# A change to a kernel

A Trainium2 kernel in Tile for eight cores. Each change is traced through the code before it is run; then its result is given, and at the end why.

## The inputs

From the reference program:

~~~python
kernel_name = 'mk_xattn_ffn_d1_seqx_r4_626ebd'
~~~

The reference program's inputs, by name, type and shape, before any split over the cores:

~~~text
x: bfloat16 [2, 512, 512]
ctx_512: bfloat16 [2, 1024, 128]
L0_xattn_Wq: bfloat16 [2048, 512]
L0_xattn_w_kc_q: bfloat16 [16, 128, 384]
L0_xattn_w_kc_kv: bfloat16 [16, 128, 128]
L0_xattn_W_qr: bfloat16 [16, 384, 64]
L0_xattn_W_kr: bfloat16 [16, 128, 64]
L0_xattn_Wo: bfloat16 [512, 2048]
L0_ffn_gate_w: bfloat16 [2048, 512]
L0_ffn_gate_b: bfloat16 [2048]
L0_ffn_val_w: bfloat16 [2048, 512]
L0_ffn_val_b: bfloat16 [2048]
L0_ffn_out_w: bfloat16 [512, 2048]
L0_ffn_out_b: bfloat16 [512]
~~~

## The kernel

This version passes the check below. Parts that the changes do not touch are left out, as marked.

~~~python
import ml_dtypes
import numpy as np
import concourse.bass as bass
import concourse.tile as tile
from concourse import mybir
from concourse.libnrt import PhysicalAddress, logical_to_physical_core_id
from concourse.kernels.custom_comms.operand import get_peer_info
BF = mybir.dt.bfloat16
F8 = mybir.dt.float8e4
F32 = mybir.dt.float32
OP = mybir.AluOpType
AF = mybir.ActivationFunctionType
AX = mybir.AxisListType
ET = mybir.EngineType
HS = ("core_b", "hbm")
ALL = ("core_a", "core_b", "hbm")
ZLO = 1e-20
ZHI = 1e30
GE = (ET.PE, ET.DVE, ET.Activation, ET.Pool, ET.SP)
MAGIC = 12582912.0
GROUP = [list(range(8))]
def input_shard_spec():
# ... lines 23 to 35 left out
def _q_tables():
    inv = (1.0 / 10000.0 ** (np.arange(0, 384, 2, dtype=np.float32) / np.float32(384))).astype(np.float32)
    f = np.arange(512, dtype=np.float32)[:, None] * inv[None, :]
    sin = np.repeat(np.sin(f), 2, axis=-1).T
    cos = np.repeat(np.cos(f), 2, axis=-1).T
    sp = np.concatenate([sin[192:], -sin[:192]], axis=0)
    t = np.stack([cos.reshape(3, 128, 512), sp.reshape(3, 128, 512)])
    return np.ascontiguousarray(t.transpose(2, 1, 0, 3)).astype(ml_dtypes.bfloat16)
def _kv_tables():
    inv = (1.0 / 10000.0 ** (np.arange(0, 128, 2, dtype=np.float32) / np.float32(128))).astype(np.float32)
    f = np.arange(1024, dtype=np.float32)[:, None] * inv[None, :]
    sin = np.repeat(np.sin(f), 2, axis=-1)
    cos = np.repeat(np.cos(f), 2, axis=-1)
    sg = np.concatenate([-sin[:, :64], sin[:, 64:]], axis=1)
    t = np.stack([cos, sg]).reshape(2, 128, 8, 128)
    return np.ascontiguousarray(t.transpose(1, 0, 2, 3)).astype(ml_dtypes.bfloat16)
def _route(arm, r):
    lg = arm.logical - arm.logical % 8 + r
    pa = PhysicalAddress.from_phys(logical_to_physical_core_id(lg, arm.node_id_4), node_id=arm.node_id_4)
    return get_peer_info(arm.pa, pa)
def _some_engines(mask, n, start):
    bits = [i for i in range(16) if mask >> i & 1]
    return sum(1 << bits[(start + k) % len(bits)] for k in range(n))
def kernel(tc: tile.TileContext, ins: dict, outs: list) -> None:
    nc = tc.nc
    V, A, T, G, SP = nc.vector, nc.scalar, nc.tensor, nc.gpsimd, nc.sync
# ... lines 62 to 65 left out
    with (
        tc.tile_pool(name="w", bufs=1) as W,
        tc.tile_pool(name="work", bufs=2) as K,
        tc.tile_pool(name="ptp", bufs=4) as PTP,
        tc.tile_pool(name="ps_s", bufs=3, space=bass.MemoryType.PSUM) as PS,
        tc.tile_pool(name="ps_a", bufs=1, space=bass.MemoryType.PSUM) as PA,
        tc.tile_pool(name="ps_c", bufs=3, space=bass.MemoryType.PSUM) as PC,
        tc.manual_schedule(engines={ET.PE, ET.DVE, ET.Activation, ET.SP, ET.Pool}),
    ):
        xt = W.tile([128, 4, 512], BF, name="xt", tag="e6")
        xr = ins["x"][0, :, :].rearrange("(t p) d -> p t d", p=128)
        ident = W.tile([128, 128], BF, name="ident")
        wq = W.tile([128, 4, 512], BF, name="wq", tag="e7")
        wqs = ins["L0_xattn_Wq"][:, :].rearrange("(h p) d -> p h d", p=128)
        wqr = W.tile([128, 4, 3, 64], BF, name="wqr")
        wkr = W.tile([128, 4, 64], BF, name="wkr")
        wkcq = W.tile([128, 4, 384], BF, name="wkcq")
        wkcqs = ins["L0_xattn_w_kc_q"][:, :, :].rearrange("h k q -> k h q")
        ctx = W.tile([128, 8, 128], BF, name="ctx")
        kvtab = W.tile([128, 2, 8, 128], BF, name="kvtab_s", tag="e8")
        qtab = W.tile([128, 3, 2, 512], BF, name="qtab_s", tag="e1")
        SP.dma_start(out=xt[:, 0, :], in_=xr[:, 0, :])
        A.dma_start(out=xt[:, 1, :], in_=xr[:, 1, :])
        SP.dma_start(out=wq[:, 0, :], in_=wqs[:, 0, :])
        A.dma_start(out=ident[:], in_=ident_d[:])
        SP.dma_start(out=xt[:, 2, :], in_=xr[:, 2, :])
        A.dma_start(out=xt[:, 3, :], in_=xr[:, 3, :])
# ... lines 93 to 101 left out
        wgv = W.tile([128, 2, 2, 512], BF, name="wgv", tag="e2")
        for i, n in enumerate(("L0_ffn_gate_w", "L0_ffn_val_w")):
            SP.dma_start(out=wgv[:, i, :, :], in_=ins[n][:, :].rearrange("(j p) d -> p j d", p=128))
        wout = W.tile([128, 4, 256], BF, name="wout")
        SP.dma_start(out=wout[:], in_=ins["L0_ffn_out_w"][:, :].rearrange("(o p) h -> p o h", p=128))
        wkv = W.tile([128, 4, 128], BF, name="wkv")
        SP.dma_start(out=wkv[:], in_=ins["L0_xattn_w_kc_kv"][:, :, :].rearrange("h k d -> k h d"))
        wo = W.tile([128, 4, 512], BF, name="wo")
# ... lines 110 to 112 left out
        xown = W.tile([128, 512], BF, name="xown")
        SP.dma_start(out=xown[:], in_=ins["x"][0, bass.ds(grp * 128, 128), :])
        gbr = W.tile([2, 2048], BF, name="gbr")
        vb = W.tile([128, 2048], BF, name="vb")
        ob = W.tile([128, 512], BF, name="ob")
# ... lines 118 to 120 left out
        negh = W.tile([128, 4], F32, name="negh")
        V.memset(negh[:], -0.5)
        onesf = W.tile([128, 128], F32, name="onesf")
        V.memset(onesf[:], 1.0)
        c128 = W.tile([128, 1], F32, name="c128")
        V.memset(c128[:], 128.0)
        wz = W.tile([128, 512], BF, name="wz")
        V.memset(wz[:], 0.0)
        kvr = W.tile([128, 8, 136], BF, name="kvr")
        G.memset(kvr[:, :, 128:129], 1.0)
        dum = W.tile([128, 1], F32, name="dum")
        A.activation(out=dum[:], in_=negh[:, 0:1], func=AF.Exp)
        def psc(dt=F32):
            return PC.tile([128, 512] if dt == F32 else [128, 1024], dt, tag="c", name="psc")
        def warm(n, m=512, pool=None):
            if pool is None:
                wp = PA.tile([128, 512], F32, tag="av", name="wp")
            else:
                wp = PS.tile([128, 512], F32, tag="sc", name="wp")
            for _ in range(n):
                T.matmul(wp[:, 0:m], lhsT=wz[:, 0:128], rhs=wz[:, 0:m], start=True, stop=True)
        def a4(ap, a=4):
            return ap.rearrange("p (a b) -> p a b", a=a)
        def ecopy(eng, dst, srct):
            if eng is A:
                A.copy(out=dst, in_=srct)
            else:
                V.tensor_copy(out=dst, in_=srct)
        wqc = W.tile([128, 4, 512], BF, name="wqc", tag="e5")
        wqm = W.tile([128, 4], F32, name="wqm")
        wqT = W.tile([128, 4, 512], BF, name="wqT")
        wqrT = W.tile([128, 2, 448], BF, name="wqrT")
        wkrT = W.tile([128, 2, 128], BF, name="wkrT")
        wfold = W.tile([128, 4, 6, 128], BF, name="wfold")
        woT = W.tile([128, 4, 512], BF, name="woT")
        vo = W.tile([128, 4, 512], BF, name="vo")
        starts = [0, 128, 256, 192, 320, 64]
        def wq_tr(h, eng=None):
            pt = psc(BF)
            for d in range(4):
                T.transpose(pt[:, d * 128 : (d + 1) * 128], wqc[:, h, d * 128 : (d + 1) * 128], ident[:])
            if eng is V:
                V.tensor_copy(out=wqT[:, :, h * 128 : (h + 1) * 128], in_=a4(pt[:, 0:512]))
            else:
                A.copy(out=wqT[:, :, h * 128 : (h + 1) * 128], in_=a4(pt[:, 0:512]))
        def rope_tr(p, eng):
            pt = psc(BF)
            for c in range(3):
                for j in range(2):
                    T.transpose(
                        pt[64 * j : 64 * j + 64, c * 128 : (c + 1) * 128], wqr[:, 2 * p + j, c, :], ident[:]
                    )
            T.transpose(
                pt[:, 384:512], wkr[:, 2 * p : 2 * p + 2, :].rearrange("p h r -> p (h r)"), ident[:]
            )
            ecopy(eng, wqrT[:, p, 0:384].rearrange("p (a c) -> p c a", c=3), a4(pt[:, 0:384], 3))
            ecopy(eng, wkrT[:, p, :], pt[:, 384:512])
            ecopy(eng, wqrT[:, p, 384:448], wqrT[:, p, 0:64])
        def fold(h, eng):
            lo = 64 * (h % 2)
            for part in range(2):
                pf = psc()
                for c in range(3):
                    s0 = starts[part * 3 + c]
                    T.matmul(
                        pf[:, c * 128 : (c + 1) * 128],
                        lhsT=wqrT[lo : lo + 64, h // 2, s0 : s0 + 128],
                        rhs=wkrT[lo : lo + 64, h // 2, :], start=True, stop=True,
                    )
                dst = wfold[:, h, part * 3 : part * 3 + 3, :]
                if eng is A:
                    A.copy(out=dst, in_=a4(pf[:, 0:384], 3))
                else:
                    V.tensor_copy(out=dst, in_=a4(pf[:, 0:384], 3))
        def vo_tr(h, eng):
            pt = psc(BF)
            for o in range(4):
                T.transpose(pt[:, o * 128 : (o + 1) * 128], wo[:, o, h * 128 : (h + 1) * 128], ident[:])
            ecopy(eng, woT[:, h, :], pt[:, 0:512])
        def vo_mm(h, eng):
            pf = psc()
            T.matmul(pf[:], lhsT=wkv[:, h, :], rhs=woT[:, h, :], start=True, stop=True)
            ecopy(eng, vo[:, h, :], pf[:])
        lnT = W.tile([128, 4, 512], BF, name="lnT", tag="f1")
        qpT = W.tile([128, 4, 512], BF, name="qpT")
        st_q = {}
        def qhk(h):
            pq = psc()
            for d in range(4):
                T.matmul(
                    pq[:], lhsT=wqT[:, d, h * 128 : (h + 1) * 128], rhs=lnT[:, d, :], start=d == 0, stop=d == 3
                )
            qT = K.tile([128, 512], BF, name="qT")
            A.copy(out=qT[:], in_=pq[:])
            st_q["qT"] = qT
            st_q["u"] = K.tile([128, 3, 2, 512], BF, name="u")
        def qbig(h, c):
            pb = psc()
            T.matmul(pb[:], lhsT=wkcq[:, h, c * 128 : (c + 1) * 128], rhs=st_q["qT"][:], start=True, stop=True)
            qb = K.tile([128, 512], BF, name="qb")
            A.copy(out=qb[:], in_=pb[:])
            for k in range(2):
                V.tensor_tensor(out=st_q["u"][:, c, k, :], in0=qb[:], in1=qtab[:, c, k, :], op=OP.mult)
        def qrot(h, cs):
            if 0 in cs:
                st_q["pq2"] = psc()
            pq2 = st_q["pq2"]
            for c in cs:
                for k in range(2):
                    T.matmul(
                        pq2[:], lhsT=wfold[:, h, k * 3 + c, :], rhs=st_q["u"][:, c, k, :],
                        start=k + c == 0, stop=k + c == 3,
                    )
            if 2 in cs:
                V.tensor_tensor(out=qpT[:, h, :], in0=pq2[:], in1=rbc[:], op=OP.mult)
        mv = W.tile([128, 4, 2], F32, name="mv")
        ve = W.tile([128, 4], F32, name="ve")
        rstd = W.tile([128, 4], F32, name="rstd")
        rbc = W.tile([128, 512], F32, name="rbc")
        identf = W.tile([128, 128], F32, name="identf")
        def ln_stats(t):
            st = K.tile([128, 6], F32, name="st")
            V.bn_stats(out=st[:], in_=xt[:, t, :])
            V.bn_aggr(out=mv[:, t, :], in_=st[:])
        def ln_rstd():
            V.tensor_scalar(out=ve[:], in0=mv[:, :, 1], scalar1=1e-5, scalar2=None, op0=OP.add)
            G.tensor_tensor(out=rstd[:], in0=ve[:], in1=negh[:], op=OP.pow)
        def ln_bcast():
            pr = psc()
            for t in range(4):
                T.matmul(
                    pr[:, t * 128 : (t + 1) * 128], lhsT=rstd[:, t : t + 1].broadcast_to([128, 128]), rhs=identf[:],
                    start=True, stop=True,
                )
            A.copy(out=rbc[:], in_=pr[:])
        def x_tr(t):
            pt = psc(BF)
            for d in range(4):
                T.transpose(pt[:, d * 128 : (d + 1) * 128], xt[:, t, d * 128 : (d + 1) * 128], ident[:])
            A.copy(out=lnT[:, :, t * 128 : (t + 1) * 128], in_=a4(pt[:, 0:512]))
        pq0 = PS.tile([128, 512], F32, tag="sc", name="pq0")
        def qhk0(t):
            for d in range(4):
                T.matmul(
                    pq0[:, t * 128 : (t + 1) * 128], lhsT=wqT[:, d, 0:128], rhs=lnT[:, d, t * 128 : (t + 1) * 128],
                    start=d == 0, stop=d == 3,
                )
        ln_stats(0)
        ln_stats(1)
        stw = K.tile([128, 6], F32, name="st")
        mvw = W.tile([128, 2], F32, name="mvw")
        V.bn_stats(out=stw[:], in_=wq[:, 0, :])
        V.bn_aggr(out=mvw[:], in_=stw[:])
        V.tensor_scalar(out=wqc[:, 0, :], in0=wq[:, 0, :], scalar1=mvw[:, 0:1], scalar2=None, op0=OP.subtract)
        V.tensor_copy(out=identf[:], in_=ident[:])
# ... lines 276 to 278 left out
        kt = W.tile([128, 8, 128], BF, name="kt")
        kc = W.tile([128, 8, 128], BF, name="kc")
        G.tensor_tensor(out=kt[:, :, 0:64], in0=ctx[:, :, 64:128], in1=kvtab[:, 1, :, 0:64], op=OP.mult)
        fall = [W.tile([128, 8, 256], BF, name="fall%d" % f) for f in range(2)]
# ... lines 283 to 293 left out
        st_q["qT"] = K.tile([128, 512], BF, name="qT")
        st_q["u"] = K.tile([128, 3, 2, 512], BF, name="u")
        A.copy(out=st_q["qT"][:], in_=pq0[:])
        rope_tr(0, A)
        warm(1)
        V.tensor_tensor(out=kt[:, :, 64:128], in0=ctx[:, :, 0:64], in1=kvtab[:, 1, :, 64:128], op=OP.mult)
        V.tensor_tensor(out=kc[:], in0=ctx[:], in1=kvtab[:, 0, :, :], op=OP.mult)
        qbig(0, 0)
        V.tensor_tensor(out=kvr[:, :, 0:128], in0=kc[:], in1=kt[:], op=OP.add)
        kvrT = W.tile([128, 1024], BF, name="kvrT")
        qbig(0, 1)
        fold(0, A)
        qbig(0, 2)
        ln_bcast()
        pk = psc(BF)
        for b in range(8):
            T.transpose(pk[:, b * 128 : (b + 1) * 128], kvr[:, b, 0:128], ident[:])
        A.copy(out=kvrT[:, 0:512], in_=pk[:, 0:512])
        qrot(0, (0, 1, 2))
        A.copy(out=kvrT[:, 512:1024], in_=pk[:, 512:1024])
        rope_tr(1, A)
        def wq_center(h):
            junk = K.tile([128, 1024], BF, name="junk", tag="ka")
            A.activation(out=junk[:, 0:512], in_=wq[:, h, :], func=AF.Identity, accum_out=wqm[:, h : h + 1])
            eng = V if h == 1 else G
            eng.tensor_scalar(
                out=wqm[:, h : h + 1], in0=wqm[:, h : h + 1], scalar1=1.0 / 512, scalar2=None, op0=OP.mult
            )
            eng.tensor_scalar(
                out=wqc[:, h, :], in0=wq[:, h, :], scalar1=wqm[:, h : h + 1], scalar2=None, op0=OP.subtract
            )
        wq_center(1)
        G.memset(fall[1][:], 0.0)
        wsrc = (wgv[:, 0, :, :], wgv[:, 1, :, :], wout[:, :, :])
        asum = W.tile([128, 3], F32, name="asum")
        hp = W.tile([128, 3], F32, name="hp")
        hn = W.tile([128, 3], F32, name="hn")
        gsc = W.tile([128, 3], F32, name="gsc")
        wgvT = W.tile([128, 2, 4, 256], BF, name="wgvT")
        woutT = W.tile([128, 2, 512], BF, name="woutT")
        wgvA = [W.tile([128, 8, 4, 256], BF, name="wgvA%d" % i) for i in range(2)]
        woutA = W.tile([128, 8, 2, 512], BF, name="woutA")
        def gam_sum(i, eng):
            if eng is A:
                junk = K.tile([128, 1024], BF, name="junk", tag="ka")
                A.activation(
                    out=junk[:], in_=wsrc[i].rearrange("p a b -> p (a b)"), func=AF.Abs,
                    accum_out=asum[:, i : i + 1],
                )
                return
            V.tensor_reduce(
                out=asum[:, i : i + 1], in_=wsrc[i].rearrange("p a b -> p (a b)"), axis=AX.X, op=OP.add,
                apply_absolute_value=True,
            )
        gall = W.tile([16, 8, 3], F32, name="gall")
        def gam_send():
            pg = psc()
            T.matmul(pg[0:16, 0:3], lhsT=onesf[:, 0:16], rhs=asum[:], start=True, stop=True)
            gs = W.tile([16, 3], F32, name="gs")
            V.tensor_copy(out=gs[:], in_=pg[0:16, 0:3])
            with tc.collective(replica_groups=GROUP, shared_outs=[gall[:]], sems=1) as cc:
                inc = cc.remote_dma_broadcast_einops(
                    gall[:], gs[:], remote_sem=cc.sems[0], repeat="R p f -> S p R f"
                )
                cc.wait_inc(cc.sems[0], inc, acquire=[gall[:]])
        def gam_get():
# ... lines 360 to 363 left out
            gam = W.tile([128, 3], F32, name="gam")
# ... lines 365 to 372 left out
        def tern_q(i):
            sf = wsrc[i].rearrange("p a b -> p (a b)")
            lo = K.tile([128, 1024], BF, name="tlo", tag="ka")
            hi = K.tile([128, 1024], BF, name="thi", tag="kc")
            qw = K.tile([128, 1024], BF, name="qw", tag="kb")
            V.tensor_scalar(out=lo[:], in0=sf, scalar1=hn[:, i : i + 1], scalar2=None, op0=OP.is_lt)
            V.tensor_scalar(out=hi[:], in0=sf, scalar1=hp[:, i : i + 1], scalar2=None, op0=OP.is_gt)
            V.tensor_tensor(out=qw[:], in0=hi[:], in1=lo[:], op=OP.subtract)
            st_w[i] = qw
        def tern_t(i):
            qw = st_w[i]
            pt = psc(BF)
            if i < 2:
                for d in range(4):
                    for j in range(2):
                        T.transpose(
                            pt[:, d * 256 + j * 128 : d * 256 + (j + 1) * 128],
                            qw[:, j * 512 + d * 128 : j * 512 + (d + 1) * 128], ident[:],
                        )
                V.tensor_copy(out=wgvT[:, i, :, :].rearrange("p a b -> p (a b)"), in_=pt[:])
            else:
                for j in range(2):
                    for o in range(4):
                        T.transpose(
                            pt[:, j * 512 + o * 128 : j * 512 + (o + 1) * 128],
                            qw[:, o * 256 + j * 128 : o * 256 + (j + 1) * 128], ident[:],
                        )
                V.tensor_copy(out=woutT[:].rearrange("p a b -> p (a b)"), in_=pt[:])
        def gather(dst, srct):
            with tc.collective(replica_groups=GROUP, shared_outs=[dst], sems=1) as cc:
                inc = cc.remote_dma_broadcast_einops(dst, srct, remote_sem=cc.sems[0], repeat="R p f -> S p R f")
                cc.wait_inc(cc.sems[0], inc, acquire=[dst])
        def gather_w(i):
            gather(
                wgvA[i][:].rearrange("p r b c -> p r (b c)"), wgvT[:, i, :, :].rearrange("p b c -> p (b c)")
            )
        def gather_o():
            gather(woutA[:].rearrange("p r a b -> p r (a b)"), woutT[:].rearrange("p a b -> p (a b)"))
        ctxA = W.tile([128, 4, 3, 128], BF, name="ctxA")
        ctxB = W.tile([128, 512], BF, name="ctxB")
        zA = W.tile([128, 3, 4], F32, name="zA")
        st_a = {}
        def S(h, lb):
            sc = PS.tile([128, 512], F32, tag="sc", name="sc")
            T.matmul(sc[:], lhsT=kvrT[:, lb * 128 : (lb + 1) * 128], rhs=qpT[:, h, :], start=True, stop=True)
            pe = PTP.tile([128, 512], BF, name="pe")
            A.activation(out=pe[:], in_=sc[:], func=AF.Exp)
            st_a[lb] = pe
        def AV(h, lb):
            if lb == 0:
                st_a["av"] = PA.tile([128, 4, 256], F32, tag="av", name="av")
            av = st_a["av"]
            for sb in range(4):
                T.matmul(
                    av[:, sb, 0:129], lhsT=st_a[lb][:, sb * 128 : (sb + 1) * 128], rhs=kvr[:, lb, 0:129],
                    start=lb == 0 and sb % 2 == 0, stop=lb == 7 and sb % 2 == 1,
                )
        def norm(h):
            av = st_a["av"]
            rz = K.tile([128, 4], F32, name="rz")
            V.reciprocal(out=rz[:], in_=av[:, :, 128])
            if h == 3:
                guard(av[:, :, 128], 4, "b")
            cn = K.tile([128, 4, 128], BF, name="cn")
            for f in range(2) if h == 3 else [slice(0, 4)]:
                fs = slice(2 * f, 2 * f + 2) if h == 3 else f
                n = 2 if h == 3 else 4
                V.tensor_tensor(
                    out=cn[:, fs, :], in0=av[:, fs, 0:128],
                    in1=rz[:, fs].unsqueeze(2).broadcast_to([128, n, 128]), op=OP.mult,
                )
            if h < 3:
                V.tensor_copy(out=zA[:, h, :], in_=av[:, :, 128])
            st_a["cn"] = cn
        def cn_tr(h):
            pt = psc(BF)
            for sb in range(4):
                T.transpose(pt[:, sb * 128 : (sb + 1) * 128], st_a["cn"][:, sb, :], ident[:])
            V.tensor_copy(out=ctxA[:, :, h, :], in_=a4(pt[:, 0:512]))
        def run(fs):
            for f in fs:
                f[0](*f[1:])
        rcA = W.tile([128, 4, 3, 128], BF, name="rcA")
        rcB = W.tile([128, 4, 128], BF, name="rcB")
        voA = []
        st_c = {}
        w1v = wgvA[1][:].rearrange("p r b c -> p r (b c)")
        wov = woutA[:].rearrange("p r a b -> p r (a b)")
        def open_group():
            voA.extend(W.tile([128, 4, 512], BF, name="voA%d" % g, tag=t) for g, t in enumerate(("e6", "e7", "e5", "e8")))
            st_c["cm"] = tc.collective(
                replica_groups=GROUP, shared_outs=[rcA[:], rcB[:], w1v, wov] + [v[:] for v in voA], sems=5, stream="p"
            )
            st_c["cc"] = st_c["cm"].__enter__()
        def group_send(i, srcf, dstf):
            cc = st_c["cc"]
            for arm in tc.SwitchCoreId([ET.Pool], n=128):
                r = arm.logical % 8
                base = r - r % 4
                trs = []
                for j in range(4):
                    pi = _route(arm, base + j)
                    trs.append(
                        bass.RemoteDMATransfer(
                            dma_engine_mask=_some_engines(pi.peer_dma_mask, 4, 4 * j),
                            srcs=[srcf(j)],
                            dsts=[bass.Dst(dstf(r % 4), rid=pi.peer_routing_id, pnc=pi.peer_pid,
                                           write_sem=cc.sems[i].sem)],
                        )
                    )
                cc.remote_dma_fused(trs)
        def wcast(i, dst, srct):
            cc = st_c["cc"]
            cc.remote_dma_broadcast_einops(dst, srct, remote_sem=cc.sems[3 + i], repeat="R p f -> S p R f")
        def vo_send():
            open_group()
            group_send(
                0, lambda j: vo[:].rearrange("p a b -> p (a b)"), lambda g: voA[g][:].rearrange("p a b -> p (a b)")
            )
        zst = {}
        def guard(z, n, tag):
            c1 = W.tile([128, n], F32, name="zc1" + tag)
            c2 = W.tile([128, n], F32, name="zc2" + tag)
            zcn = W.tile([128, 1], F32, name="zcn" + tag)
            V.tensor_scalar(out=c1[:], in0=z, scalar1=ZLO, scalar2=None, op0=OP.is_ge)
            V.scalar_tensor_tensor(
                out=c2[:], in0=z, scalar=ZHI, in1=c1[:], op0=OP.is_le, op1=OP.mult, accum_out=zcn[:]
            )
            zst[tag] = zcn
        def flag(tag, eng):
            pz = PC.tile([128, 512], F32, tag="c", name="pz")
            T.matmul(pz[0:1, 0:1], lhsT=zst[tag][:], rhs=onesf[:, 0:1], start=True, stop=True)
            zi = W.tile([1, 1], mybir.dt.int32, name="zi" + tag)
            ecopy(eng, zi[:], pz[0:1, 0:1])
            zst[tag] = zi
        def fallback(off, qs, dst, pp):
            def fps(dt=F32):
                return pp[0].tile([128, 512] if dt == F32 else [128, 1024], dt, tag=pp[1], name="fps")
            m2 = K.tile([128, 2], F32, name="m2")
            nm = K.tile([128, 1], F32, name="nm")
            for f in range(2):
                sc = fps()
                T.matmul(sc[:], lhsT=qs, rhs=kvrT[:, 512 * f : 512 * f + 512], start=True, stop=True)
                V.tensor_reduce(out=m2[:, f : f + 1], in_=sc[:], axis=AX.X, op=OP.max)
            V.tensor_reduce(out=nm[:], in_=m2[:], axis=AX.X, op=OP.max)
            V.tensor_scalar(out=nm[:], in0=nm[:], scalar1=-1.0, scalar2=None, op0=OP.mult)
            pf = K.tile([128, 1024], BF, name="pf", tag="ka")
            for f in range(2):
                sc = fps()
                T.matmul(sc[:], lhsT=qs, rhs=kvrT[:, 512 * f : 512 * f + 512], start=True, stop=True)
                A.activation(out=pf[:, 512 * f : 512 * f + 512], in_=sc[:], func=AF.Exp, bias=nm[:])
            pT = fps(BF)
            for lb in range(8):
                T.transpose(pT[:, lb * 128 : (lb + 1) * 128], pf[:, lb * 128 : (lb + 1) * 128], ident[:])
            pfT = K.tile([128, 1024], BF, name="pfT", tag="kb")
            V.tensor_copy(out=pfT[:], in_=pT[:])
            avf = fps()
            for lb in range(8):
                T.matmul(
                    avf[:, 0:129], lhsT=pfT[:, lb * 128 : (lb + 1) * 128], rhs=kvr[:, lb, 0:129],
                    start=lb == 0, stop=lb == 7,
                )
            rzf = K.tile([128, 1], F32, name="rzf")
            V.reciprocal(out=rzf[:], in_=avf[:, 128:129])
            cnf = K.tile([128, 128], BF, name="cnf")
            V.tensor_scalar(out=cnf[:], in0=avf[:, 0:128], scalar1=rzf[:], scalar2=None, op0=OP.mult)
            pc = fps(BF)
            T.transpose(pc[:, 0:128], cnf[:], ident[:])
            V.tensor_copy(out=dst, in_=pc[:, 0:128])
        def redo(tag, full, hs):
            good = nc.values_load(zst[tag][0:1, 0:1], engines=GE, min_val=0, max_val=full)
            with tc.If(good < full):
                with tc.For_i(0, 4, 1) as it:
                    off = it * 128
                    for h in hs:
                        if h == 3:
                            dst = ctxB[:, bass.ds(off, 128)]
                        else:
                            dst = ctxA[:].rearrange("p a b c -> p (a b c)")[:, bass.ds(it * 384 + h * 128, 128)]
                        fallback(off, qpT[:, h, bass.ds(off, 128)], dst, (PS, "sc") if tag == "b" else (PC, "c"))
        def guard_a():
            guard(zA[:].rearrange("p a b -> p (a b)"), 12, "a")
        def send_a():
            redo("a", 1536, (0, 1, 2))
            group_send(
                1, lambda j: ctxA[:, j, :, :].rearrange("p a b -> p (a b)"),
                lambda g: rcA[:, g, :, :].rearrange("p a b -> p (a b)"),
            )
        fills = {
            0: {2: [(wq_tr, 1, V), (wq_center, 2), (gam_sum, 0, V), (gam_sum, 1, V)],
                4: [(fold, 1, V), (gam_sum, 2, A)], 9: [(wq_tr, 2), (gam_send,), (vo_tr, 0, V), (vo_mm, 0, V)]},
            1: {2: [(fold, 2, V), (wq_center, 3)], 4: [(gam_get,), (tern_q, 0)], 6: [(vo_tr, 1, A)], 8: [(tern_t, 0), (gather_w, 0)],
                9: [(wq_tr, 3), (vo_mm, 1, A), (vo_tr, 2, V)]},
            2: {2: [(fold, 3, V), (vo_mm, 2, A), (vo_tr, 3, V)], 3: [(vo_mm, 3, V), (vo_send,)]},
            3: {2: [(guard_a,)], 3: [(flag, "a", V)], 5: [(send_a,), (tern_q, 1)], 6: [(tern_q, 2)],
                9: [(tern_t, 1)]},
        }
        for h in range(4):
            def fill(k):
                run(fills[h].get(k, []))
# ... lines 573 to 610 left out
            AV(h, 7)
            norm(h)
        xs = psc()
        T.matmul(xs[:], lhsT=ident[:], rhs=xown[:], start=True, stop=False)
        flag("b", A)
        def xs_mm(g, h):
            T.matmul(
                xs[:], lhsT=rcA[:, g, h, :] if h < 3 else rcB[:, g, :], rhs=voA[g][:, h, :], start=False,
                stop=g == 3 and h == 3,
            )
        cc = st_c["cc"]
        cc.wait_inc(cc.sems[0], 16, acquire=[v[:] for v in voA])
        cc.wait_inc(cc.sems[1], 16, acquire=[rcA[:]])
        for f in range(2):
            if f == 0:
                for h in range(3):
                    xs_mm(0, h)
            else:
                xs_mm(1, 0)
            pt = PS.tile([128, 1024], BF, tag="sc", name="pt3")
            for k in range(2):
                T.transpose(pt[:, k * 128 : (k + 1) * 128], st_a["cn"][:, 2 * f + k, :], ident[:])
            ecopy((A, V)[f], ctxB[:, 256 * f : 256 * f + 256], pt[:, 0:256])
        redo("b", 512, (3,))
        group_send(2, lambda j: ctxB[:, j * 128 : (j + 1) * 128], lambda g: rcB[:, g, :])
        wcast(0, wgvA[1][:].rearrange("p r b c -> p r (b c)"), wgvT[:, 1, :, :].rearrange("p b c -> p (b c)"))
        for g in range(1, 4):
            for h in range(3):
                if g > 1 or h > 0:
                    xs_mm(g, h)
        tern_t(2)
        wcast(1, woutA[:].rearrange("p r a b -> p r (a b)"), woutT[:].rearrange("p a b -> p (a b)"))
        cc.wait_inc(cc.sems[2], 16, acquire=[rcB[:]])
        for g in range(4):
            xs_mm(g, 3)
        A.activation(out=dum[:], in_=negh[:, 0:1], func=AF.Silu)
        st2 = W.tile([128, 6], F32, name="st2")
        mv2 = W.tile([128, 2], F32, name="mv2")
        V.bn_stats(out=st2[:], in_=xs[:])
        V.bn_aggr(out=mv2[:], in_=st2[:])
        ve2 = W.tile([128, 1], F32, name="ve2")
        rs2 = W.tile([128, 1], F32, name="rs2")
        rl2 = W.tile([128, 1], F32, name="rl2")
        r127 = W.tile([128, 1], F32, name="r127")
        V.tensor_scalar(out=ve2[:], in0=mv2[:, 1:2], scalar1=1e-5, scalar2=None, op0=OP.add)
        G.tensor_tensor(out=rs2[:], in0=ve2[:], in1=negh[:, 0:1], op=OP.pow)
        G.tensor_scalar(out=rl2[:], in0=rs2[:], scalar1=127.0 * 1e5, scalar2=None, op0=OP.mult)
        xc = W.tile([128, 512], F32, name="xc", tag="e5")
        V.tensor_scalar(out=xc[:], in0=xs[:], scalar1=mv2[:, 0:1], scalar2=None, op0=OP.subtract)
        mx = W.tile([128, 1], F32, name="mx")
        V.tensor_reduce(out=mx[:], in_=xc[:], axis=AX.X, op=OP.max, apply_absolute_value=True)
        imx = W.tile([128, 1], F32, name="imx")
        V.reciprocal(out=imx[:], in_=mx[:])
        sx = W.tile([128, 1], F32, name="sx")
        V.tensor_scalar(out=sx[:], in0=imx[:], scalar1=127.0, scalar2=rl2[:], op0=OP.mult, op1=OP.min)
        warm(17)
        xq = W.tile([128, 512], BF, name="xq")
        xq1 = W.tile([128, 512], F32, name="xq1", tag="e4")
        xqT = W.tile([128, 4, 128], BF, name="xqT")
        xb = W.tile([128, 512], F32, name="xb", tag="e8")
        sls = [slice(0, 256), slice(256, 512)]
        for sl in sls:
            V.tensor_scalar(out=xq1[:, sl], in0=xc[:, sl], scalar1=sx[:], scalar2=127.0, op0=OP.mult, op1=OP.min)
        for sl in sls:
            V.tensor_scalar(out=xq1[:, sl], in0=xq1[:, sl], scalar1=-128.0, scalar2=MAGIC, op0=OP.max, op1=OP.add)
        for sl in sls:
            V.tensor_scalar(out=xq[:, sl], in0=xq1[:, sl], scalar1=MAGIC, scalar2=None, op0=OP.subtract)
        gx = W.tile([128, 1], F32, name="gx")
        V.tensor_scalar(out=gx[:], in0=mx[:], scalar1=rs2[:], scalar2=1e-5, op0=OP.mult, op1=OP.max)
        sgv = W.tile([128, 2], F32, name="sgv")
        V.tensor_scalar(out=sgv[:], in0=gsc[:, 0:2], scalar1=gx[:], scalar2=None, op0=OP.mult)
        for f in range(2):
            pt = psc(BF)
            for d in range(2):
                T.transpose(
                    pt[:, d * 128 : (d + 1) * 128], xq[:, f * 256 + d * 128 : f * 256 + (d + 1) * 128], ident[:]
                )
            A.copy(out=xqT[:, 2 * f : 2 * f + 2, :].rearrange("p a b -> p (a b)"), in_=pt[:, 0:256])
        warm(2)
        isg = W.tile([128, 1], F32, name="isg")
        V.reciprocal(out=isg[:], in_=sgv[:, 0:1])
        hl = W.tile([128, 2], BF, name="hl")
        V.tensor_copy(out=hl[:, 0:1], in_=isg[:])
        V.tensor_tensor(out=hl[:, 1:2], in0=isg[:], in1=hl[:, 0:1], op=OP.subtract)
        hlT = W.tile([2, 128], BF, name="hlT")
        hh = W.tile([128, 4, 512], F32, name="hh", tag="e1")
        hm = W.tile([128, 5], F32, name="hm")
        hf = hh[:].rearrange("p a b -> p (a b)")
        x3 = W.tile([128, 512], F32, name="x3", tag="e4")
        A.copy(out=x3[:], in_=xs[:])
        G.tensor_tensor(out=xb[:], in0=x3[:], in1=ob[:], op=OP.add)
        cc.wait_inc(cc.sems[3], 16, acquire=[w1v])
        cc.wait_inc(cc.sems[4], 16, acquire=[wov])
        st_c["cm"].__exit__(None, None, None)
        chunks = ((0, 512), (512, 512), (1024, 512), (1536, 256), (1792, 256))
        def hmax(c):
            c0, w = chunks[c]
            V.tensor_reduce(
                out=hm[:, c : c + 1], in_=hf[:, c0 : c0 + w], axis=AX.X, op=OP.max, apply_absolute_value=True
            )
        for c, (c0, w) in enumerate(chunks):
            cs = slice(c0, c0 + w)
            ga = PS.tile([128, 512], F32, tag="sc", name="ga")
            va = psc()
            def wsl(i, d):
                if w == 512:
                    return wgvA[i][:, 2 * c : 2 * c + 2, d, :]
                return wgvA[i][:, c0 // 256, d, :]
            def val_mm():
                for d in range(4):
                    T.matmul(va[:, 0:w], lhsT=xqT[:, d, :], rhs=wsl(1, d), start=d == 0, stop=d == 3)
            if c < 3:
                val_mm()
            if c == 0:
                ph = psc(BF)
                T.transpose(ph[0:2, 0:128], hl[:], ident[:])
                V.tensor_copy(out=hlT[:], in_=ph[0:2, 0:128])
            for d in range(4):
# ... lines 729 to 732 left out
            g2 = K.tile([128, 512], F32, name="g2", tag="kb")
            v1 = K.tile([128, 512], F32, name="v1", tag="kc")
# ... lines 735 to 742 left out
        mh = W.tile([128, 1], F32, name="mh")
        V.tensor_reduce(out=mh[:], in_=hm[:], axis=AX.X, op=OP.max)
        imh = W.tile([128, 1], F32, name="imh")
        V.reciprocal(out=imh[:], in_=mh[:])
        sh = W.tile([128, 1], F32, name="sh")
        V.tensor_scalar(out=sh[:], in0=imh[:], scalar1=127.0, scalar2=127.0 * 1e5, op0=OP.mult, op1=OP.min)
        warm(13)
        hqT = W.tile([128, 16, 128], BF, name="hqT", tag="f1")
        po = [PA.tile([128, 512], F32, tag="av", name="po2a"), PS.tile([128, 512], F32, tag="sc", name="po2b")]
        q1 = [K.tile([128, 512], F32, name="q1", tag=("ka", "kb", "kb", "kc")[c]) for c in range(4)]
        hq = [K.tile([128, 512], BF, name="hq", tag=("qT", "qT", "qb", "qb")[c]) for c in range(4)]
        pts = {}
        def q_r(c):
            A.activation(out=q1[c][:], in_=hh[:, c, :], func=AF.Relu, scale=sh[:], bias=c128[:])
        def q_v(c):
            if c == 0:
                for sl in sls:
                    V.tensor_scalar(
                        out=q1[0][:, sl], in0=hh[:, 0, sl], scalar1=sh[:], scalar2=127.0, op0=OP.mult, op1=OP.min
                    )
                for sl in sls:
                    V.tensor_scalar(
                        out=q1[0][:, sl], in0=q1[0][:, sl], scalar1=-128.0, scalar2=MAGIC, op0=OP.max, op1=OP.add
                    )
                for sl in sls:
                    V.tensor_scalar(out=hq[0][:, sl], in0=q1[0][:, sl], scalar1=MAGIC, scalar2=None, op0=OP.subtract)
            else:
                V.tensor_scalar(out=q1[c][:], in0=q1[c][:], scalar1=255.0, scalar2=MAGIC, op0=OP.min, op1=OP.add)
                V.tensor_scalar(
                    out=hq[c][:], in0=q1[c][:], scalar1=MAGIC + 128.0, scalar2=None, op0=OP.subtract
                )
        def q_t(c):
            pts[c] = psc(BF)
            for j in range(4):
                T.transpose(pts[c][:, j * 128 : (j + 1) * 128], hq[c][:, j * 128 : (j + 1) * 128], ident[:])
        def q_e(c, eng):
            dst = hqT[:, 4 * c : 4 * c + 4, :].rearrange("p a b -> p (a b)")
            if eng is A:
                A.copy(out=dst, in_=pts[c][:, 0:512])
            else:
                V.tensor_copy(out=dst, in_=pts[c][:, 0:512])
        def q_m(c):
            for f in range(2):
                for j in range(4):
                    k = 4 * c + j
                    T.matmul(
                        po[f][:, 0:256], lhsT=hqT[:, k, :], rhs=woutA[:, k // 2, k % 2, 256 * f : 256 * f + 256],
                        start=k == 0, stop=k == 15,
                    )
        def q_mm(ks):
            for k in ks:
                for f in range(2):
                    T.matmul(
                        po[f][:, 0:256], lhsT=hqT[:, k, :], rhs=woutA[:, k // 2, k % 2, 256 * f : 256 * f + 256],
                        start=k == 0, stop=k == 15,
                    )
        q_r(1)
        q_r(2)
        q_v(0)
        for f in range(2):
            pts[0] = psc(BF)
            for j in range(2):
                T.transpose(pts[0][:, j * 128 : (j + 1) * 128], hq[0][:, 256 * f + j * 128 : 256 * f + (j + 1) * 128],
                            ident[:])
            ecopy(A, hqT[:, 2 * f : 2 * f + 2, :].rearrange("p a b -> p (a b)"), pts[0][:, 0:256])
        q_r(3)
        q_v(1)
        q_v(2)
        warm(1, pool=PS)
        q_mm((0, 1))
        q_t(1)
        q_e(1, V)
        q_mm((2, 3))
        q_t(2)
        q_e(2, A)
        q_v(3)
        q_mm((4, 5, 6, 7))
        q_t(3)
        q_e(3, V)
        q_mm((8, 9, 10, 11))
        q_m(3)
        so = W.tile([128, 1], F32, name="so")
        V.tensor_scalar(out=so[:], in0=mh[:], scalar1=1e-5, scalar2=gsc[:, 2:3], op0=OP.max, op1=OP.mult)
        fin = W.tile([128, 2, 256], BF, name="fin")
        oview = out[:, :, :].rearrange("b (g p) d -> p (b g) d", p=128)
        for f in range(2):
            V.scalar_tensor_tensor(
                out=fin[:, f, :], in0=po[f][:, 0:256], scalar=so[:], in1=xb[:, 256 * f : 256 * f + 256],
                op0=OP.mult, op1=OP.add,
            )
        with tc.collective(
# ... lines 834 to 847 left out
        for f in range(2):
            (SP if f == 0 else A).dma_start(out=oview[:, :, 256 * f : 256 * f + 256], in_=fall[f][:])
~~~

## The check

Each version is built for the chip and then run in the instruction-level simulator with its race detector on. The run must end, and the outputs must be finite and agree with the reference within bounds. A version can fail by a data race, a semaphore race, a deadlock, NaN or inf, wrong values, a read of memory that it has not written, or a refusal by the build. The simulator fills memory that was never written with NaN and refuses most reads of bytes that still belong to an earlier tile. Tile gives a tile its slot at its first write; tiles of one tag take their slots in the order in which the code first writes them, while other ready work may be reordered; a deadlock over slots is found when the kernel is built. The race detector takes semaphore waits and drains, with what follows from them, as order. Queue order serves between TensorE's matmuls and transposes, except in the row-tile case below; on another engine it does not order a compute instruction's write after an earlier compute instruction's read, whatever the distance. It also counts as data races, when nothing orders them, two engines on one PSUM bank and 32-partition quadrant, reads included; two matmuls from different row tiles of one tiling mode into one bank and quadrant; and two Pool instructions in which different Q7 cores both read or both write the same 16 partitions, the cores being counted from each operand's start partition. A wait on an engine's compute instruction covers its earlier compute instructions. Most reads of SBUF or PSUM bytes last written under another tensor's name are refused, padding included.

## Change 1, to the kernel above

~~~diff
--- before.py
+++ after.py
@@ -153,7 +153,9 @@
         wkrT = W.tile([128, 2, 128], BF, name="wkrT")
         wfold = W.tile([128, 4, 6, 128], BF, name="wfold")
         woT = W.tile([128, 4, 512], BF, name="woT")
-        vo = W.tile([128, 4, 512], BF, name="vo")
+        vo = W.tile([128, 2052], BF, name="vo")
+        wom = W.tile([128, 4], F32, name="wom")
+        wob = W.tile([128, 4], BF, name="wob")
         starts = [0, 128, 256, 192, 320, 64]
         def wq_tr(h, eng=None):
             pt = psc(BF)
@@ -192,15 +194,41 @@
                     A.copy(out=dst, in_=a4(pf[:, 0:384], 3))
                 else:
                     V.tensor_copy(out=dst, in_=a4(pf[:, 0:384], 3))
-        def vo_tr(h, eng):
+        def vo_tr(h):
             pt = psc(BF)
             for o in range(4):
                 T.transpose(pt[:, o * 128 : (o + 1) * 128], wo[:, o, h * 128 : (h + 1) * 128], ident[:])
-            ecopy(eng, woT[:, h, :], pt[:, 0:512])
+            hs = slice(h, h + 1)
+            A.activation(out=woT[:, h, :], in_=pt[:, 0:512], func=AF.Identity, accum_out=wom[:, hs])
+            G.tensor_scalar(out=wob[:, hs], in0=wom[:, hs], scalar1=1.0 / 512, scalar2=None, op0=OP.mult)
+            G.tensor_scalar(out=wom[:, hs], in0=wom[:, hs], scalar1=-1.0 / 512, scalar2=None, op0=OP.mult)
+            G.tensor_scalar(
+                out=woT[:, h, :], in0=woT[:, h, :], scalar1=1.0, scalar2=wom[:, hs], op0=OP.mult, op1=OP.add
+            )
         def vo_mm(h, eng):
             pf = psc()
             T.matmul(pf[:], lhsT=wkv[:, h, :], rhs=woT[:, h, :], start=True, stop=True)
-            ecopy(eng, vo[:, h, :], pf[:])
+            ecopy(eng, vo[:, h * 512 : (h + 1) * 512], pf[:])
+        def vo_mean():
+            pf = psc()
+            for h in range(4):
+                T.matmul(pf[:, h : h + 1], lhsT=wkv[:, h, :], rhs=wob[:, h : h + 1], start=True, stop=True)
+            V.tensor_copy(out=vo[:, 2048:2052], in_=pf[:, 0:4])
+        mvx = W.tile([128, 2], F32, name="mvx")
+        ones2 = W.tile([2, 512], BF, name="ones2")
+        nmT = W.tile([2, 128], BF, name="nmT")
+        def x_mean():
+            st = K.tile([128, 6], F32, name="st")
+            V.bn_stats(out=st[:], in_=xown[:])
+            V.bn_aggr(out=mvx[:], in_=st[:])
+            nm2 = W.tile([128, 2], BF, name="nm2")
+            V.tensor_scalar(out=nm2[:, 0:1], in0=mvx[:, 0:1], scalar1=-1.0, scalar2=None, op0=OP.mult)
+            V.scalar_tensor_tensor(
+                out=nm2[:, 1:2], in0=mvx[:, 0:1], scalar=-1.0, in1=nm2[:, 0:1], op0=OP.mult, op1=OP.subtract
+            )
+            pn = psc(BF)
+            T.transpose(pn[0:2, 0:128], nm2[:], ident[:])
+            V.tensor_copy(out=nmT[:], in_=pn[0:2, 0:128])
         lnT = W.tile([128, 4, 512], BF, name="lnT", tag="f1")
         qpT = W.tile([128, 4, 512], BF, name="qpT")
         st_q = {}
@@ -324,6 +352,7 @@
             )
         wq_center(1)
         G.memset(fall[1][:], 0.0)
+        G.memset(ones2[:], 1.0)
         wsrc = (wgv[:, 0, :, :], wgv[:, 1, :, :], wout[:, :, :])
         asum = W.tile([128, 3], F32, name="asum")
         hp = W.tile([128, 3], F32, name="hp")
@@ -459,7 +488,7 @@
         w1v = wgvA[1][:].rearrange("p r b c -> p r (b c)")
         wov = woutA[:].rearrange("p r a b -> p r (a b)")
         def open_group():
-            voA.extend(W.tile([128, 4, 512], BF, name="voA%d" % g, tag=t) for g, t in enumerate(("e6", "e7", "e5", "e8")))
+            voA.extend(W.tile([128, 2052], BF, name="voA%d" % g, tag=t) for g, t in enumerate(("e6", "e7", "e5", "e8")))
             st_c["cm"] = tc.collective(
                 replica_groups=GROUP, shared_outs=[rcA[:], rcB[:], w1v, wov] + [v[:] for v in voA], sems=5, stream="p"
             )
@@ -487,7 +516,7 @@
         def vo_send():
             open_group()
             group_send(
-                0, lambda j: vo[:].rearrange("p a b -> p (a b)"), lambda g: voA[g][:].rearrange("p a b -> p (a b)")
+                0, lambda j: vo[:], lambda g: voA[g][:]
             )
         zst = {}
         def guard(z, n, tag):
@@ -560,12 +589,11 @@
             )
         fills = {
             0: {2: [(wq_tr, 1, V), (wq_center, 2), (gam_sum, 0, V), (gam_sum, 1, V)],
-                4: [(fold, 1, V), (gam_sum, 2, A)], 9: [(wq_tr, 2), (gam_send,), (vo_tr, 0, V), (vo_mm, 0, V)]},
-            1: {2: [(fold, 2, V), (wq_center, 3)], 4: [(gam_get,), (tern_q, 0)], 6: [(vo_tr, 1, A)], 8: [(tern_t, 0), (gather_w, 0)],
-                9: [(wq_tr, 3), (vo_mm, 1, A), (vo_tr, 2, V)]},
-            2: {2: [(fold, 3, V), (vo_mm, 2, A), (vo_tr, 3, V)], 3: [(vo_mm, 3, V), (vo_send,)]},
-            3: {2: [(guard_a,)], 3: [(flag, "a", V)], 5: [(send_a,), (tern_q, 1)], 6: [(tern_q, 2)],
-                9: [(tern_t, 1)]},
+                4: [(fold, 1, V), (gam_sum, 2, A)], 9: [(wq_tr, 2), (gam_send,), (vo_tr, 0)]},
+            1: {2: [(fold, 2, V), (wq_center, 3)], 4: [(gam_get,), (tern_q, 0)], 5: [(vo_mm, 0, V)], 6: [(vo_tr, 1)],
+                8: [(tern_t, 0), (gather_w, 0), (vo_tr, 2)], 9: [(wq_tr, 3), (vo_mm, 1, A), (vo_tr, 3)]},
+            2: {2: [(fold, 3, V), (vo_mm, 2, A)], 3: [(vo_mm, 3, V), (vo_mean,), (vo_send,)], 5: [(x_mean,)]},
+            3: {2: [(guard_a,)], 3: [(flag, "a", V)], 5: [(send_a,), (tern_q, 1)], 6: [(tern_q, 2)]},
         }
         for h in range(4):
             def fill(k):
@@ -611,32 +639,36 @@
             AV(h, 7)
             norm(h)
         xs = psc()
+        pmn = PS.tile([128, 512], F32, tag="sc", name="pmn")
         T.matmul(xs[:], lhsT=ident[:], rhs=xown[:], start=True, stop=False)
+        T.matmul(xs[:], lhsT=nmT[:], rhs=ones2[:], start=False, stop=False)
         flag("b", A)
         def xs_mm(g, h):
             T.matmul(
-                xs[:], lhsT=rcA[:, g, h, :] if h < 3 else rcB[:, g, :], rhs=voA[g][:, h, :], start=False,
-                stop=g == 3 and h == 3,
+                xs[:], lhsT=rcA[:, g, h, :] if h < 3 else rcB[:, g, :], rhs=voA[g][:, h * 512 : (h + 1) * 512],
+                start=False, stop=g == 3 and h == 3,
+            )
+        def xm_mm(g, h):
+            T.matmul(
+                pmn[:, 0:1], lhsT=rcA[:, g, h, :] if h < 3 else rcB[:, g, :],
+                rhs=voA[g][:, 2048 + h : 2049 + h], start=g + h == 0, stop=g == 3 and h == 3,
             )
         cc = st_c["cc"]
         cc.wait_inc(cc.sems[0], 16, acquire=[v[:] for v in voA])
         cc.wait_inc(cc.sems[1], 16, acquire=[rcA[:]])
         for f in range(2):
-            if f == 0:
-                for h in range(3):
-                    xs_mm(0, h)
-            else:
-                xs_mm(1, 0)
+            xs_mm(0, f)
             pt = PS.tile([128, 1024], BF, tag="sc", name="pt3")
             for k in range(2):
                 T.transpose(pt[:, k * 128 : (k + 1) * 128], st_a["cn"][:, 2 * f + k, :], ident[:])
             ecopy((A, V)[f], ctxB[:, 256 * f : 256 * f + 256], pt[:, 0:256])
         redo("b", 512, (3,))
         group_send(2, lambda j: ctxB[:, j * 128 : (j + 1) * 128], lambda g: rcB[:, g, :])
+        tern_t(1)
         wcast(0, wgvA[1][:].rearrange("p r b c -> p r (b c)"), wgvT[:, 1, :, :].rearrange("p b c -> p (b c)"))
-        for g in range(1, 4):
+        for g in range(4):
             for h in range(3):
-                if g > 1 or h > 0:
+                if g > 0 or h > 1:
                     xs_mm(g, h)
         tern_t(2)
         wcast(1, woutA[:].rearrange("p r a b -> p r (a b)"), woutT[:].rearrange("p a b -> p (a b)"))
@@ -644,37 +676,45 @@
         for g in range(4):
             xs_mm(g, 3)
         A.activation(out=dum[:], in_=negh[:, 0:1], func=AF.Silu)
-        st2 = W.tile([128, 6], F32, name="st2")
-        mv2 = W.tile([128, 2], F32, name="mv2")
-        V.bn_stats(out=st2[:], in_=xs[:])
-        V.bn_aggr(out=mv2[:], in_=st2[:])
+        v2 = W.tile([128, 1], F32, name="v2")
         ve2 = W.tile([128, 1], F32, name="ve2")
         rs2 = W.tile([128, 1], F32, name="rs2")
-        rl2 = W.tile([128, 1], F32, name="rl2")
-        r127 = W.tile([128, 1], F32, name="r127")
-        V.tensor_scalar(out=ve2[:], in0=mv2[:, 1:2], scalar1=1e-5, scalar2=None, op0=OP.add)
-        G.tensor_tensor(out=rs2[:], in0=ve2[:], in1=negh[:, 0:1], op=OP.pow)
-        G.tensor_scalar(out=rl2[:], in0=rs2[:], scalar1=127.0 * 1e5, scalar2=None, op0=OP.mult)
-        xc = W.tile([128, 512], F32, name="xc", tag="e5")
-        V.tensor_scalar(out=xc[:], in0=xs[:], scalar1=mv2[:, 0:1], scalar2=None, op0=OP.subtract)
+        sqj = K.tile([128, 512], BF, name="sqj", tag="qb")
+        A.activation(out=sqj[:], in_=xs[:], func=AF.Square, scale=512.0**-0.5, accum_out=v2[:])
         mx = W.tile([128, 1], F32, name="mx")
-        V.tensor_reduce(out=mx[:], in_=xc[:], axis=AX.X, op=OP.max, apply_absolute_value=True)
+        V.tensor_reduce(out=mx[:], in_=xs[:], axis=AX.X, op=OP.max, apply_absolute_value=True)
         imx = W.tile([128, 1], F32, name="imx")
         V.reciprocal(out=imx[:], in_=mx[:])
         sx = W.tile([128, 1], F32, name="sx")
-        V.tensor_scalar(out=sx[:], in0=imx[:], scalar1=127.0, scalar2=rl2[:], op0=OP.mult, op1=OP.min)
-        warm(17)
+        V.tensor_scalar(
+            out=sx[:], in0=imx[:], scalar1=127.0, scalar2=127.0 * 1e5 * 1e-5**-0.5, op0=OP.mult, op1=OP.min
+        )
+        warm(3)
+        for g in range(4):
+            for h in range(4):
+                xm_mm(g, h)
+        warm(5)
         xq = W.tile([128, 512], BF, name="xq")
         xq1 = W.tile([128, 512], F32, name="xq1", tag="e4")
         xqT = W.tile([128, 4, 128], BF, name="xqT")
         xb = W.tile([128, 512], F32, name="xb", tag="e8")
         sls = [slice(0, 256), slice(256, 512)]
-        for sl in sls:
-            V.tensor_scalar(out=xq1[:, sl], in0=xc[:, sl], scalar1=sx[:], scalar2=127.0, op0=OP.mult, op1=OP.min)
-        for sl in sls:
-            V.tensor_scalar(out=xq1[:, sl], in0=xq1[:, sl], scalar1=-128.0, scalar2=MAGIC, op0=OP.max, op1=OP.add)
-        for sl in sls:
-            V.tensor_scalar(out=xq[:, sl], in0=xq1[:, sl], scalar1=MAGIC, scalar2=None, op0=OP.subtract)
+        A.activation(out=xq1[:, sls[1]], in_=xs[:, sls[1]], func=AF.Relu, scale=sx[:], bias=c128[:])
+        V.tensor_scalar(
+            out=xq1[:, sls[0]], in0=xs[:, sls[0]], scalar1=sx[:], scalar2=127.0, op0=OP.mult, op1=OP.min
+        )
+        V.tensor_scalar(
+            out=xq1[:, sls[0]], in0=xq1[:, sls[0]], scalar1=-128.0, scalar2=MAGIC, op0=OP.max, op1=OP.add
+        )
+        V.tensor_scalar(out=xq[:, sls[0]], in0=xq1[:, sls[0]], scalar1=MAGIC, scalar2=None, op0=OP.subtract)
+        V.tensor_scalar(
+            out=xq1[:, sls[1]], in0=xq1[:, sls[1]], scalar1=255.0, scalar2=MAGIC, op0=OP.min, op1=OP.add
+        )
+        V.tensor_scalar(
+            out=xq[:, sls[1]], in0=xq1[:, sls[1]], scalar1=MAGIC + 128.0, scalar2=None, op0=OP.subtract
+        )
+        V.tensor_scalar(out=ve2[:], in0=v2[:], scalar1=1e-5, scalar2=None, op0=OP.add)
+        G.tensor_tensor(out=rs2[:], in0=ve2[:], in1=negh[:, 0:1], op=OP.pow)
         gx = W.tile([128, 1], F32, name="gx")
         V.tensor_scalar(out=gx[:], in0=mx[:], scalar1=rs2[:], scalar2=1e-5, op0=OP.mult, op1=OP.max)
         sgv = W.tile([128, 2], F32, name="sgv")
@@ -697,7 +737,9 @@
         hm = W.tile([128, 5], F32, name="hm")
         hf = hh[:].rearrange("p a b -> p (a b)")
         x3 = W.tile([128, 512], F32, name="x3", tag="e4")
-        A.copy(out=x3[:], in_=xs[:])
+        mt = W.tile([128, 1], F32, name="mt")
+        V.tensor_tensor(out=mt[:], in0=pmn[:, 0:1], in1=mvx[:, 0:1], op=OP.add)
+        A.activation(out=x3[:], in_=xs[:], func=AF.Identity, bias=mt[:])
         G.tensor_tensor(out=xb[:], in0=x3[:], in1=ob[:], op=OP.add)
         cc.wait_inc(cc.sems[3], 16, acquire=[w1v])
         cc.wait_inc(cc.sems[4], 16, acquire=[wov])
@@ -781,21 +823,12 @@
                 A.copy(out=dst, in_=pts[c][:, 0:512])
             else:
                 V.tensor_copy(out=dst, in_=pts[c][:, 0:512])
-        def q_m(c):
-            for f in range(2):
-                for j in range(4):
-                    k = 4 * c + j
-                    T.matmul(
-                        po[f][:, 0:256], lhsT=hqT[:, k, :], rhs=woutA[:, k // 2, k % 2, 256 * f : 256 * f + 256],
-                        start=k == 0, stop=k == 15,
-                    )
-        def q_mm(ks):
+        def q_mm(ks, f):
             for k in ks:
-                for f in range(2):
-                    T.matmul(
-                        po[f][:, 0:256], lhsT=hqT[:, k, :], rhs=woutA[:, k // 2, k % 2, 256 * f : 256 * f + 256],
-                        start=k == 0, stop=k == 15,
-                    )
+                T.matmul(
+                    po[f][:, 0:256], lhsT=hqT[:, k, :], rhs=woutA[:, k // 2, k % 2, 256 * f : 256 * f + 256],
+                    start=k == 0, stop=k == 15,
+                )
         q_r(1)
         q_r(2)
         q_v(0)
@@ -809,18 +842,21 @@
         q_v(1)
         q_v(2)
         warm(1, pool=PS)
-        q_mm((0, 1))
+        q_mm((0, 1, 2, 3), 0)
         q_t(1)
         q_e(1, V)
-        q_mm((2, 3))
+        q_mm((0, 1, 2, 3), 1)
         q_t(2)
         q_e(2, A)
         q_v(3)
-        q_mm((4, 5, 6, 7))
+        q_mm((4, 5, 6, 7), 0)
+        q_mm((4, 5), 1)
         q_t(3)
         q_e(3, V)
-        q_mm((8, 9, 10, 11))
-        q_m(3)
+        q_mm((8, 9, 10, 11), 0)
+        q_mm((6, 7), 1)
+        q_mm((12, 13, 14, 15), 0)
+        q_mm((8, 9, 10, 11, 12, 13, 14, 15), 1)
         so = W.tile([128, 1], F32, name="so")
         V.tensor_scalar(out=so[:], in0=mh[:], scalar1=1e-5, scalar2=gsc[:, 2:3], op0=OP.max, op1=OP.mult)
         fin = W.tile([128, 2, 256], BF, name="fin")
~~~

### Trace

1. Hunks in order.
 - `vo` becomes `[128, 2052]` BF; `wom` (F32) and `wob` (BF) are new.
 - `vo_tr` evacuates through `A.activation(... accum_out=wom)` and centres `woT` on Pool; `vo_mean` and `x_mean` each take a `psc()` bank; `mvx`, `ones2`, `nmT`, `nm2` are new.
 - `G.memset(ones2[:], 1.0)`.
 - `voA` becomes `[128, 2052]` in tags e6, e7, e5, e8; `vo_send` sends whole tiles on sem 0.
 - `fills`: vo work spread out, `x_mean` at h=2 k=5, `(tern_t, 1)` dropped from h=3 k=9.
 - Tail: `pmn` (tag "sc"), a K=2 matmul into `xs`, `xm_mm`; `tern_t(1)` now sits after `redo("b", ...)` and `group_send(2, ...)`.
 - LN: bn_stats replaced by a Square accumulation; `xc`, `rl2`, `st2`, `mv2`, `r127` removed; Relu half on ScalarE.
 - `x3` gets the bias `mt`; `q_mm(ks, f)` replaces `q_mm`/`q_m`.

2. `vo_tr`: ScalarE writes `woT[:, h, :]` and `wom[:, h]`, Pool reads `wom` into `wob`, overwrites `wom` with its negated mean, then updates `woT` in place. All Pool operands start at partition 0 and are in SBUF, so each Q7 core touches only its own 16 partitions. No PSUM operand reaches Pool. `vo_mm(h)` reads `woT` afterwards: h=0 at (1,5), h=1 at (1,9), h=2 at (2,2), h=3 at (2,3), each after its `vo_tr`. Tile tracks these dependences.

3. `vo_mean` reads `wob` columns 0 to 3, all written by then, and writes `vo[:, 2048:2052]` from four one-column matmuls. Each uses `start=True` in one bank; by the Trainium skill's PSUM page `first_mm` clears bits and not data, and nothing accumulates here, so the four columns stay. `vo` is therefore fully written (4 × 512 + 4) before `vo_send`.

4. Does the 2052-wide send break sem 0? Each of four senders uses 4 engines per destination, giving 4 × 4 = 16, which is what `wait_inc(cc.sems[0], 16, ...)` expects. The two ends have equal shapes. Indices `2048 + h` to `2049 + h` end at 2052. Closed.

5. Space. Padding to 32 B, `vo` and the four e-tags grow from 4096 to 4128 B: +160. New: `ones2` 1024, `nmT` 256, and `wom`, `wob`, `mvx`, `nm2`, `mt`, `v2` 32 each = 192. Removed: 4 × 32 = 128. Net +1504 B. Printed W tiles total about 174,912 B afterwards, work about 31,552 (u 12,288; ka, kb, kc 12,288; qT, qb, cn 6,144; cnf 512; small ones 320), ptp 4,096: 210,560 B against about 212,800. About 2.2 KiB remain, less any tile in omitted lines. The printed lines show it fitting.

6. `nmT` matmul: `lhsT` `[2, 128]`, `rhs` `[2, 512]`, both starting at partition 0, `nmT` written in `x_mean` and `ones2` by the memset. It is row position 0; the other `xs` matmuls span the whole array, so there are not two row tiles of one tiling mode. `start=False` after the identity matmul's `start=True` adds. The hi/lo mean pair subtracts the mean of `xown`; the centred `vo` removes the rest. `mt` restores the mean through `pmn` plus `mvx`. Consistent.

7. `pmn` slot: it is first written by `xm_mm`, after `pt3` and any fallback tiles, so it does not hold an "sc" slot during `redo("b")`. It is released after `mt`, ahead of the first `ga`. `xs` holds one of three "c" slots, leaving two for `pz` and the `psc` tiles. Closed.

8. ScalarE and VectorE both read `xs` (Square against `tensor_reduce`, Relu half against the first half). One bank; Tile serialises two engines on one bank. `xq1` halves are disjoint; the Relu form adds 128, clamps at 255 and subtracts `MAGIC + 128.0`, which matches the other half. The cap with `1e-5**-0.5` differs from `rl2` only for extremely small deviations.

9. Now the moved `tern_t(1)`. Question: does anything between its old and new positions need what it released? `tern_q(i)` makes `qw = K.tile([128, 1024], BF, name="qw", tag="kb")` and `st_w[i] = qw`; `tern_t(i)` is its reader. K has `bufs=2`, so tag kb has two slots.
 - h=1: `tern_q(0)` at k=4 takes a slot; `tern_t(0)` at k=8 frees it.
 - h=3 k=5: `send_a` runs `redo("a", ...)` first; `pfT` (kb) finds a slot, because `qw0` is done. Then `tern_q(1)` writes `qw1`.
 - h=3 k=6: `tern_q(2)` writes `qw2`. Both slots of kb are held.
 - h=3 k=9 is now absent, so `qw1` stays live.

10. Next comes `redo("b", 512, (3,))`. Its body is `with tc.If(good < full): with tc.For_i(0, 4, 1)` around `fallback`, which writes `pfT = K.tile([128, 1024], BF, name="pfT", tag="kb")` by `V.tensor_copy(out=pfT[:], in_=pT[:])`. This first write needs a kb slot. One slot awaits the transposes of `tern_t(1)`, the other those of `tern_t(2)`. Both are now coded after the If.

11. Could the scheduler pull `tern_t(1)` ahead of the If? All five engines are listed in `tc.manual_schedule(engines={...})`, and a Tile If schedules its contents as a discrete unit, with no interleaving of outside instructions. The block uses PE itself: `avf` matmuls read `pfT`. So PE in the block waits for VectorE's `pfT`, `pfT` waits for a kb release, and that release waits for PE transposes beyond the block. A cycle. That the branch is rarely taken at run time does not help, since slots are given while the kernel is built.

12. Was the cycle absent before? With `(tern_t, 1)` at h=3 k=9, `qw1` was read before `redo("b")`, leaving one slot for `pfT` beside `qw2`; one is enough for the loop body. Tag ka is no second trouble: `tlo` dies within `tern_q`, so `pf` has a slot.

13. Remaining: `q_mm` covers k 0 to 15 for each f. f=0: 0–3, 4–7, 8–11, 12–15; f=1: 0–3, 4–5, 6–7, 8–15. k=0 starts, k=15 stops, and `hqT` parts are written before their reads. `sqj` in tag qb and `xb` in e8 (after `xm_mm` reads `voA[3]`) have free predecessors.

14. Ranking: the kb slot cycle is certain on every schedule and is met while the kernel is built, ahead of any run. The thin SBUF margin is a lesser possibility. The forecast is a deadlock over the slots of tag "kb", between `pfT` in the fallback of `redo("b")` and the held `qw1` and `qw2`.

Verdict before the run: it deadlocks (chance of passing: 5 in 100).

### Result

The version deadlocked.

~~~text
concourse.bass_interp.DeadlockException: Deadlock detected!
Tile pfT_1462 (needed by I-1423, BassTileConditionalBlock from kernel.py::573) is waiting for a slot of tag 'kb' of pool 'work' (bufs=2); all of that tag's slots are held by qw_1341, qw_1355.
If the tiles on a line above must be live at the same time, raise bufs= for their tag or give some of them another tag.
Core 0, ins I-1480, BassTileSwitchBlock from kernel.py::498 deadlocked waiting for instruction I-1479, InstTensorCopy from kernel.py::570 to complete in instruction I-1480
Core 0, ins I-1480, BassTileSwitchBlock from kernel.py::498 deadlocked waiting for instruction I-1423, BassTileConditionalBlock from kernel.py::573 to start in instruction I-1480
Core 0, ins I-1610, InstMatmult from kernel.py::417 deadlocked waiting for instruction I-1423, BassTileConditionalBlock from kernel.py::573 to start in instruction I-1610
Core 0, ins I-1611, InstMatmult from kernel.py::417 deadlocked waiting for instruction I-1610, InstMatmult from kernel.py::417 to start in instruction I-1611
Core 0, ins I-1612, InstMatmult from kernel.py::417 deadlocked waiting for instruction I-1611, InstMatmult from kernel.py::417 to start in instruction I-1612
Core 0, ins I-1614, InstMatmult from kernel.py::417 deadlocked waiting for instr
~~~

## Trying a fix

Steps 9 to 11 found it: qw_1341 and qw_1355 are qw1 and qw2; I-1423 (line 573) needs a kb slot for pfT_1462, while line 417's transposes, I-1610 onward, wait for I-1423. The message is cut. Tag kc frees pfT and keeps the later tern_t(1).

~~~diff
--- before.py
+++ after.py
@@ -554,5 +554,5 @@
             for lb in range(8):
                 T.transpose(pT[:, lb * 128 : (lb + 1) * 128], pf[:, lb * 128 : (lb + 1) * 128], ident[:])
-            pfT = K.tile([128, 1024], BF, name="pfT", tag="kb")
+            pfT = K.tile([128, 1024], BF, name="pfT", tag="kc")
             V.tensor_copy(out=pfT[:], in_=pT[:])
             avf = fps()
~~~

Both thi tiles of tag kc have their last reader inside tern_q, ahead of redo("b"), so pfT finds a slot whether or not the branch runs. Tag kc already holds 2048 B tiles for two slots, so space stays unchanged, and v1 and q1 come later. The remaining risk is a second fault hidden by the deadlock: the one-column matmuls, the mean terms or the 2052-column sends. Chance of passing: 84 in 100.

The patched version passed the check.

The pass confirms that changing one word, the tag of `pfT`, breaks the cycle, and no second fault shows behind it; the patched version was not run on a chip. The patch cures the fault for the check and keeps all of change 1, the later `tern_t(1)` included. It gives up little: `pfT` may now wait for a `thi` tile, last read by the subtraction in `tern_q`. The pass does not measure how much SBUF is left.

## Why change 1 failed

The rule that decides the case is that tiles of one tag share its `bufs` slots, and that a Tile `If` is scheduled as one unit: a slot that its body needs must be free without any instruction that is ordered after it, as the transposes of line 417 are here. The message itself shows both parts. The branch need not ever be taken. Before the change, the `tern_t(1)` fill at h=3, k=9 left the body one slot.

On a chip. The build stops while the instructions are being ordered, so no program exists and nothing reaches a chip.

The trace in hindsight. The forecast was right. Steps 9 to 11 decided it, and step 12 holds too: one free slot of `kb` was enough before.

The counts of step 5 come out the same: +1504 B, and 174,912 + 31,552 + 4,096 = 210,560 B. The margin doubt raised there and in step 14 is settled as far as fitting goes: the patched version keeps these tiles, adds no space and builds. For this check, the pass is also in line with steps 2 to 4, 6, 8 and 13. The claim of step 7 about `pmn` rests on the rule that a slot is given at the first write; the patched version leaves the `tile()` call where it was and passes.

Steps 2, 9 and 12 lean on the left-out head loop for when the fills run.

To carry over. When a change moves the last reader of a pooled tile past a Tile `If`, count the slots of that tile's tag held across the block: if its body needs a slot of that tag, they must not fill `bufs`, even if the branch is never taken.
